# A change to a kernel

A Trainium2 kernel in raw Bass. Each change is traced through the code before it is run; then its result is given, and at the end why.

## The inputs

From the reference program:

~~~python
kernel_name = 'mk_gnn_preln_d2_gnn_r8_4f386d'
_drawn_inputs = setup_inputs
def setup_inputs(seed: int=0):
    np.random.seed(seed)
    _w = jnp.asarray
    def _rec_inputs():
        import jax
        import jax.numpy as jnp
        _gk = jax.random.key(seed)
        x = -0.0005121 + 1.001 * jax.random.normal(jax.random.fold_in(_gk, 1), (12500, 32), jnp.float32)
        src = jax.random.randint(jax.random.fold_in(_gk, 2), (400000,), 0, 12500, jnp.int32)
        dst = jax.random.randint(jax.random.fold_in(_gk, 3), (400000,), 0, 12500, jnp.int32)
        _o = jnp.argsort(dst, stable=True)
        src = src[_o]
        dst = dst[_o]
        edge_attr_32 = -9.77346e-05 + 0.999888 * jax.random.normal(jax.random.fold_in(_gk, 12), (400000, 32), jnp.float32)
        node_vec1 = jax.random.uniform(jax.random.fold_in(_gk, 13), (12500, 1), jnp.float32, 0.0, 0.999991)
        node_vec1_n2 = jax.random.uniform(jax.random.fold_in(_gk, 14), (12500, 1), jnp.float32, 0.0, 0.999991)
        return (x, src, dst, edge_attr_32, node_vec1, node_vec1_n2)
    x, src, dst, edge_attr_32, node_vec1, node_vec1_n2 = _rec_inputs()
    def _L0_gnn_setup():
        import jax, jax.numpy as jnp
        import numpy as np
        N_NODES = 12500
        N_EDGES = 200000
        D_FEAT = 32
        key = jax.random.key(seed)
        k1, k2, k3, k4, k5 = jax.random.split(key, 5)
        src_feats = jax.random.normal(k1, (N_NODES, D_FEAT), dtype=jnp.float32)
        cj = jax.random.uniform(k2, (N_NODES, 1), dtype=jnp.float32)
        ci = jax.random.uniform(k3, (N_NODES, 1), dtype=jnp.float32)
        src_idx = jax.random.randint(k4, (N_EDGES,), 0, N_NODES, dtype=jnp.int32)
        dst_idx = jax.random.randint(k5, (N_EDGES,), 0, N_NODES, dtype=jnp.int32)
        return {'src_feats': src_feats, 'cj': cj, 'ci': ci, 'src_idx': src_idx, 'dst_idx': dst_idx}
    _L0_gnn_all = _L0_gnn_setup()
    _L0_gnn_in = {k: v for k, v in _L0_gnn_all.items() if k in ()}
    del _L0_gnn_all
    def _L1_gnn_setup():
        import jax, jax.numpy as jnp
        import numpy as np
        N_NODES = 6250
        N_EDGES = 200000
        D_FEAT = 32
        key = jax.random.key(seed)
        k1, k2, k3, k4 = jax.random.split(key, 4)
        node_feat = jax.random.normal(k1, (N_NODES, D_FEAT), dtype=jnp.float32)
        edge_feat = jax.random.normal(k2, (N_EDGES, D_FEAT), dtype=jnp.float32)
        eps = jnp.zeros((1,), dtype=jnp.float32)
        src = jax.random.randint(k3, (N_EDGES,), 0, N_NODES, dtype=jnp.int64)
        dst = jax.random.randint(k4, (N_EDGES,), 0, N_NODES, dtype=jnp.int64)
        return {'node_feat': node_feat, 'edge_feat': edge_feat, 'eps': eps, 'src': src, 'dst': dst}
    _L1_gnn_all = _L1_gnn_setup()
    _L1_gnn_in = {k: v for k, v in _L1_gnn_all.items() if k in ('eps',)}
    del _L1_gnn_all
    return {'x': x, 'src': src, 'dst': dst, 'edge_attr_32': edge_attr_32, 'node_vec1': node_vec1, 'node_vec1_n2': node_vec1_n2, 'L1_gnn_eps': _L1_gnn_in['eps']}
def setup_inputs(seed=0):
    import zlib
    import numpy as np
    out = dict(_drawn_inputs(seed))
    spreads = {}
    factors = {}
    for name, (base, spread) in spreads.items():
        noise = np.random.default_rng([zlib.crc32(name.encode()), seed]).standard_normal(out[name].shape)
        drawn = base * np.exp(spread * noise) if base else spread * noise
        out[name] = jnp.asarray(drawn.astype(out[name].dtype))
    for name, factor in factors.items():
        out[name] = (out[name] * factor).astype(out[name].dtype)
    return out
~~~

## The kernel

This version passes the check below. Parts that the changes do not touch are left out, as marked.

~~~python
import concourse.bass as bass
from concourse import mybir
from contextlib import ExitStack
F32 = mybir.dt.float32
I32 = mybir.dt.int32
F16 = mybir.dt.float16
BF16 = mybir.dt.bfloat16
ALU = mybir.AluOpType
ACT = mybir.ActivationFunctionType
AX = mybir.AxisListType.X
LN_EPS = 1e-5
def gnn_two_layers(nc, x, src, dst, edge_attr, node_vec1, node_vec1_n2, eps, out):
    N, F = x.shape
    E = src.shape[0]
    P = 128
    J = 25
    UNITS = E // (P * J)
    SORTED = 3
    BATCHES = -(-UNITS // SORTED)
    LAST = UNITS - (BATCHES - 1) * SORTED
    PADDED = BATCHES * SORTED
    assert E == UNITS * P * J and UNITS <= P and BATCHES % 2 == 0
    ROUNDS = (BATCHES - 6) // 2
    SE = SORTED * J
    NP = 125
    C = N // NP
    CHUNKS = 4
    CC = C // CHUNKS
    assert N == NP * C and C == CHUNKS * CC
    BUCKETS = C // 2
    TILES = 2 * BUCKETS
    CAP = 2 * P
    SLOTS = TILES * P
    GROUP = 10
    HALF = GROUP // 2
    GROUPS = TILES // GROUP
    assert TILES == GROUPS * GROUP and GROUPS % 2 == 0 and GROUP % 2 == 0
    S = 3
    WIDE = S * F
    WS = 128
    WA = 320
    WT = 224
    UP = WA - WT
    Q = P // F
    QN = (P // Q) * C
    KQ = QN // WS
    assert Q * QN >= N and QN == KQ * WS
    ACC = QN + WA
    FARS = Q * KQ
    ROW = F + 1
    LAYERS = 2
    HELPED = CHUNKS - 1
    TO_INTEGER = 1.5 * 2.0 ** 23
    PAD = 10
    assert TILES % PAD == 0
    MESSAGES = 4
# ... lines 57 to 64 left out
    table0 = nc.dram_tensor("table0", (N, WIDE), BF16, kind="Internal").ap()
    table1 = nc.dram_tensor("table1", (N, F), F32, kind="Internal").ap()
    table0_v = table0.rearrange("(p c) f -> p c f", c=C)
    table1_v = table1.rearrange("(p c) f -> p c f", c=C)
    records = nc.dram_tensor("records", (BATCHES * SLOTS + 2 * SE * P, ROW), F32, kind="Internal").ap()
    records_b = records[0:BATCHES * SLOTS, :].rearrange("(b p t) w -> b p (t w)", p=P, t=TILES)
    ctx = ExitStack()
    with ctx:
        def sb(name, shape, dt=F32):
            return ctx.enter_context(nc.sbuf_tensor(name, shape, dt))
        def pb(name, shape, dt=F32):
            return ctx.enter_context(nc.psum_tensor(name, shape, dt))
        def sem(name):
            return ctx.enter_context(nc.semaphore(name))
        ident = sb("ident", [P, P])
        ident16 = sb("ident16", [P, P], F16)
        before = sb("before", [P, P], F16)
# ... lines 82 to 154 left out
        dst_rel = sb("dst_rel", [P, 2, TILES])
        summed = sb("summed", [P, MESSAGES, GROUP, F])
        message = sb("message", [P, J, WIDE], BF16)
        GE = GROUP * P
        SIZES = [2 * 2 * GE, 2 * GROUP * WA, MESSAGES * GROUP * WIDE, 2 * GE]
# ... lines 160 to 163 left out
        def dst_onehot(g, t):
            room = dst_room[:, g % 2, 0:WA] if t == 0 else dst_room[:, g % 2, WA + (t - 1) * WT:WA + t * WT]
            return room if g == 0 and t == 0 else room[:, 0:WT]
        sorted_message = arena[:, starts[2]:starts[2] + SIZES[2]].rearrange("p (k t w) -> p k t w", k=MESSAGES, t=GROUP)
        key_row = arena[0:NP, starts[3]:starts[3] + SIZES[3]].bitcast(F16).rearrange("p (k e) -> p k e", k=2)
        PIECE = CC * F
# ... lines 170 to 182 left out
        BANK = 512
# ... lines 184 to 194 left out
        def per_layer(name):
            return [sem(f"{name}{l}") for l in range(LAYERS)]
        def per_half(name):
            return [sem(f"{name}_{h}") for h in range(2)]
        def per_layer_half(name):
            return [[sem(f"{name}{l}_{h}") for h in range(2)] for l in range(LAYERS)]
# ... lines 201 to 255 left out
        sum_ready = sem("sum_ready")
        first_ready = sem("first_ready")
        left_ready = sem("left_ready")
        second_ready = sem("second_ready")
        message_ready = per_layer("message_ready")
        sorted_done = per_layer("sorted_done")
        sorted_copied = per_layer("sorted_copied")
# ... lines 263 to 282 left out
        def chunk(k):
            return slice(k * CC, (k + 1) * CC)
        def per_node(t, k):
            return t[:, chunk(k)].unsqueeze(2).to_broadcast([NP, CC, F])
        def center(eng, k):
            return eng.tensor_tensor(centered[:, chunk(k), :], xs[:, chunk(k), :], per_node(mean, k), ALU.subtract)
        def add_product(eng, k):
            return eng.tensor_tensor(xs[:, chunk(k), :], xs[:, chunk(k), :], product[k], ALU.add)
        def is_first(b):
            return isinstance(b, int) and b == 0
        def left_after(b):
            return BATCHES - 1 - b if isinstance(b, int) else 2
        def over_batches(eng, body):
            for b in range(2):
                body(b, b, 1)
            with eng.Fori(0, ROUNDS) as r:
                body(r * 2 + 2, 0, r + 2)
                body(r * 2 + 3, 1, r + 2)
            for b in range(2 + 2 * ROUNDS, BATCHES):
                body(b, b % 2, b // 2 + 1)
        def ahead(l, b, h, u, g):
            if 0 <= g < GROUPS:
                return b, h, u, g
            if g >= GROUPS and l == 1 and left_after(b) > 0:
                return b + 1, 1 - h, u + h, g - GROUPS
            return None
        def over_groups(l, b, step):
            for g in range(-3 if l == 0 else -6 if is_first(b) else 0, GROUPS):
                step(g)
        def at_least(eng, semaphore, value):
            if not isinstance(value, int) or value > 0:
                eng.wait_ge(semaphore, value)
        def any_beyond(eng):
            eng.wait_ge(flag_ready, 1)
            return eng.value_load(any_far_i[0:1, 0:1], min_val=0, max_val=1)
        def is_last(b):
            return left_after(b) == 0
        def units_in(b):
            return LAST if is_last(b) else SORTED
        def up(b):
            return 0 if is_last(b) and LAST < SORTED else UP
        def all_units(b, u):
            return SORTED * (u - 1) + units_in(b)
        def batch_units(b):
            return bass.ds(b * SORTED, units_in(b))
        @block.sync
        def _(sp):
            def sp_at_least(semaphore, value):
                if not isinstance(value, int) or value > 0:
                    sp.wait_ge(semaphore, value)
                    sp.sem_inc(loads_begun, 1)
            def load_src_sorted(b, h):
                n = units_in(b)
                sp.dma_start(src_sorted[:, h, 0:n * J].rearrange("p (v j) -> p v j", j=J),
                             src_v[batch_units(b), :, :].rearrange("v p j -> p v j")).then_inc(src_sorted_loaded[h], 16)
            def load_stage(b, h):
                for v in range(units_in(b)):
                    sp.dma_start(stage[:, h, v * J:(v + 1) * J, 0:F],
                                 attr_v[bass.ds(b * SORTED + v, 1), :, :].rearrange("o p (j f) -> (o p) j f", f=F)).then_inc(stage_loaded[h], 16)
            def fill(b, h):
                sp.dma_start(records_b[bass.ds(b, 1), :, :].rearrange("o p (k n) -> (o p) k n", k=TILES // PAD),
                             pad[:].rearrange("p t w -> p (t w)").unsqueeze(1).to_broadcast([P, TILES // PAD, PAD * ROW])).then_inc(padded[h], 16)
            def load_record(l, b, h):
                sp.dma_start(record[:, h, :, :].rearrange("p t w -> p (t w)"),
                             records_b[bass.ds(b, 1), :, :].rearrange("o p n -> (o p) n")).then_inc(record_loaded[l][h], 16)
# ... lines 348 to 362 left out
            def step0(b, h, u):
                left = left_after(b)
                if left >= 2:
                    sp_at_least(scans_ready, b + 1)
                    load_src_sorted(b + 2, h)
                sp_at_least(scattered[h], 16 * J * all_units(b, u))
                sp_at_least(key_rows_ready[0], 2 * GROUPS * (b - 1))
                sp_at_least(dst_onehot_ready[0], GROUPS * (b - 1))
                load_record(0, b, h)
                if left >= 2:
                    load_stage(b + 2, h)
                    fill(b + 2, h)
            over_batches(sp, step0)
            def load_far(l, s):
                sp.dma_start(src_far[:], src_v[bass.ds(s, 1), :, :].rearrange("o p j -> (o p) j")).then_inc(far_loaded[l], 16)
                sp.dma_start(dst_far[:], dst_v[bass.ds(s, 1), :, :].rearrange("o p j -> (o p) j")).then_inc(far_loaded[l], 16)
                if l == 1:
                    sp.dma_start(attr.rearrange("p j f -> p (j f)"),
                                 attr_v[bass.ds(s, 1), :, :].rearrange("o p n -> (o p) n")).then_inc(far_loaded[l], 16)
            def far_loads(l):
                with sp.If(any_beyond(sp) > 0):
                    with sp.Fori(0, UNITS) as s:
                        sp_at_least(far_added[l], s * FARS + 1)
                        load_far(l, s)
                    sp_at_least(far_added[l], UNITS * FARS + 1)
            far_loads(0)
            sp_at_least(key_rows_ready[0], 2 * GROUPS * (BATCHES - 1))
            sp_at_least(dst_onehot_ready[0], GROUPS * (BATCHES - 1))
            load_record(1, 0, 0)
            sp_at_least(key_rows_ready[0], 2 * GROUPS * BATCHES)
            sp_at_least(dst_onehot_ready[0], GROUPS * BATCHES)
            load_record(1, 1, 1)
            def step1(b, h, u):
                left = left_after(b)
                if left >= 2:
                    sp_at_least(key_rows_ready[1], 2 * GROUPS * (b + 1))
                    sp_at_least(dst_onehot_ready[1], GROUPS * (b + 1))
                    sp_at_least(sum_ready, GROUPS * (b + 1))
                    load_record(1, b + 2, h)
            over_batches(sp, step1)
            far_loads(1)
        @block.gpsimd
        def _(pool):
            pool.memset(zero[:], 0.0).then_inc(ln_eps_ready, 1)
            pool.memset(ln_eps[:], LN_EPS).then_inc(ln_eps_ready, 1)
            pool.memset(ident[:], 0.0).then_inc(pool_steps, 1)
            pool.memset(before[:], 0.5).then_inc(pool_steps, 1)
            pool.iota(bucket_iota[:], pattern=[[1, BUCKETS], [0, J]], base=0, channel_multiplier=0,
                      allow_small_or_imprecise_dtypes=True).then_inc(consts_ready, 1)
            pool.memset(not_first[:], 1.0).then_inc(pool_steps, 1)
            pool.wait_ge(pool_steps, 3)
            pool.affine_select(out=ident[:], in_=ident[:], compare_op=ALU.not_equal, fill=1.0, base=0,
                               pattern=[[-1, P]], channel_multiplier=1).then_inc(ident_ready, 1)
            pool.memset(not_first[:, :, 0:1], 0.0).then_inc(consts_ready, 1)
            pool.affine_select(out=before[:], in_=before[:], compare_op=ALU.is_ge, fill=-0.5, base=-1,
                               pattern=[[1, P]], channel_multiplier=-1).then_inc(consts_ready, 1)
            pool.memset(halves[:], 0.5).then_inc(consts_ready, 1)
            pool.memset(less_halves[:], -0.5).then_inc(consts_ready, 1)
            pool.iota(batch_start[:], pattern=[[SLOTS, BATCHES]], base=-TILES, channel_multiplier=0,
                      allow_small_or_imprecise_dtypes=True).then_inc(consts_ready, 1)
            pool.iota(trash[:], pattern=[[SE * P, 2], [P, SE]], base=BATCHES * SLOTS, channel_multiplier=1,
                      allow_small_or_imprecise_dtypes=True).then_inc(consts_ready, 1)
            pool.iota(window_iota[:], pattern=[[1, WA]], base=0, channel_multiplier=0,
                      allow_small_or_imprecise_dtypes=True).then_inc(consts_ready, 1)
            pool.iota(row_key[:], pattern=[[P, 2]], base=0, channel_multiplier=1,
                      allow_small_or_imprecise_dtypes=True).then_inc(consts_ready, 1)
            pool.iota(far_start[:], pattern=[[WS, FARS]], base=0, channel_multiplier=0,
                      allow_small_or_imprecise_dtypes=True).then_inc(consts_ready, 1)
            def scatter(b, h, u):
                pool.wait_ge(ranked, b + 1)
                pool.wait_ge(stage_loaded[h], 16 * all_units(b, u))
                pool.wait_ge(padded[h], 16 * u)
                pool.sem_inc(scatters_begun, 1)
                for e in range(units_in(b) * J):
                    pool.indirect_dma_start(
                        records, bass.IndirectOffsetOnAxis(ap=place_i[:, h, e:e + 1], axis=0),
                        stage[:, h, e, :], None).then_inc(scattered[h], 16)
            over_batches(pool, scatter)
            def far_gathers(l):
                with pool.If(any_beyond(pool) > 0):
                    pool.wait_ge(table_stored[l], 16 * CHUNKS)
                    with pool.Fori(0, UNITS) as s:
                        pool.wait_ge(far_loaded[l], (32 if l == 0 else 48) * (s + 1))
                        pool.sem_inc(gathers_begun, 1)
                        for j in range(J):
                            pool.indirect_dma_start(
                                message[:, j, :] if l == 0 else rows[:, j, :], None, table0 if l == 0 else table1,
                                bass.IndirectOffsetOnAxis(ap=src_far[:, j:j + 1], axis=0)).then_inc(far_gathered[l], 16)
            far_gathers(0)
            for k in range(HELPED):
                pool.wait_ge(product_ready, k + 1)
                add_product(pool, k).then_inc(x1_ready, 1)
                pool.wait_ge(mean_ready, k + 1)
                center(pool, k).then_inc(centered_ready, 1)
            far_gathers(1)
        @block.scalar
        def _(act):
            act.wait_ge(ln_eps_ready, 2)
            nc.scalar.activation(root_eps[:], ln_eps[:], ACT.Sqrt)
            def square(l, k):
                if l == 0 or k < HELPED:
                    act.wait_ge(centered_ready, l * CHUNKS + k + 1)
                else:
                    act.wait_ge(last_centered, 1)
                nc.scalar.activation(squares[k], centered[:, chunk(k), :], ACT.Square).then_inc(squares_ready, 1)
            def deviation(l, k):
                act.wait_ge(var_ready, l * CHUNKS + k + 1)
                nc.scalar.activation(std[:, chunk(k)], sumsq[:, chunk(k)], ACT.Sqrt, bias=ln_eps[0:NP, 0:1],
                                     scale=1.0 / F).then_inc(std_ready, 1)
            def table_part1(l, k):
                act.wait_ge(table_ready, l * CHUNKS + k + 1)
                if l == 1 and k == 0:
                    act.wait_ge(table_stored[0], 16 * CHUNKS)
                nc.scalar.activation(parts[:, chunk(k), 0:F], centered[:, chunk(k), :], ACT.Copy).then_inc(part1_ready, 1)
            def store_table(l, k):
                if l == 0:
                    act.wait_ge(parts_ready, k + 1)
                    act.dma_start(table0_v[:, chunk(k), :], parts[:, chunk(k), :]).then_inc(table_stored[0], 16)
                else:
                    act.wait_ge(table_ready, CHUNKS + k + 1)
                    act.dma_start(table1_v[:, chunk(k), :], centered[:, chunk(k), :]).then_inc(table_stored[1], 16)
            def copy_prefix(b):
                act.wait_ge(prefix_ready, b + 1)
                nc.scalar.activation(prefix16[:, 0:units_in(b) * BUCKETS], prefix[:, 0:units_in(b) * BUCKETS], ACT.Copy).then_inc(prefix_copied, 1)
            def clear_acc(l):
                if l == 0:
                    act.wait_ge(keys_built, 2)
                else:
                    act.wait_ge(nodes_ready, CHUNKS)
                nc.scalar.activation(acc[:], zero[:, 0:1].to_broadcast([P, ACC]), ACT.Copy).then_inc(acc_zeroed, 1)
            for l in range(LAYERS):
                def node_rows():
                    for i in range(CHUNKS + 3):
                        if 0 <= i - 2 < CHUNKS:
                            deviation(l, i - 2)
                        if i < CHUNKS:
                            square(l, i)
                        if 0 <= i - 3 < CHUNKS:
                            if l == 1:
                                store_table(l, i - 3)
                            table_part1(l, i - 3)
                    if l == 0:
                        for k in range(CHUNKS):
                            store_table(l, k)
                def copy_keys(b, h, u, g):
                    nth = GROUPS * b + g
                    for k in range(2):
                        act.wait_ge(key_rows_ready[l], 2 * nth + k + 1)
                        if k == 0:
                            at_least(act, src_onehot_ready[l], 2 * nth - 2)
                        nc.scalar.activation(key_row[:, g % 2, k * HALF * P:(k + 1) * HALF * P],
                                             key_rows[k][0:NP, 0:HALF * P], ACT.Copy).then_inc(key_rows_copied[l], 1)
                def copy_candidates(b, h, u, g):
                    nth = GROUPS * b + g
                    at_least(act, sorted_done[l], nth - 3)
                    for k in range(2):
                        act.wait_ge(candidates_ready[l], 2 * nth + k + 1)
                        nc.scalar.activation(
                            sorted_message[:, (2 * h + g) % MESSAGES, k * HALF:(k + 1) * HALF, :],
                            candidates[k][:, 0:HALF * WIDE].rearrange("p (t w) -> p t w", t=HALF), ACT.Copy).then_inc(message_ready[l], 1)
                def first_part(b, h, u, g):
                    nth = GROUPS * b + g
                    at_least(act, sorted_done[l], nth - 3)
                    act.wait_ge(sum_ready, nth + 1)
                    nc.scalar.activation(sorted_message[:, (2 * h + g) % MESSAGES, :, 0:F], summed[:, (2 * h + g) % MESSAGES, :, :],
                                         ACT.Relu).then_inc(first_ready, 1)
                def second_part(b, h, u, g):
                    act.wait_ge(left_ready, GROUPS * b + g + 1)
                    nc.scalar.activation(sorted_message[:, (2 * h + g) % MESSAGES, :, F:2 * F], summed[:, (2 * h + g) % MESSAGES, :, :],
                                         ACT.Copy).then_inc(second_ready, 1)
                def copy_sorted(b, h):
                    act.wait_ge(sorted_done[l], GROUPS * (b + 1))
                    at_least(act, sorted_joined_ready[l], b)
                    nc.scalar.activation(sorted_sums[:], sorted_agg[h][0:WIDE, 0:WA], ACT.Copy).then_inc(sorted_copied[l], 1)
                if l == 0:
# ... lines 538 to 545 left out
                def step0(b, h, u):
                    if left_after(b) >= 2:
                        copy_prefix(b + 2)
                    def group(g):
                        if ahead(l, b, h, u, g + 3):
                            copy_keys(*ahead(l, b, h, u, g + 3))
                        if ahead(l, b, h, u, g + 2):
                            copy_candidates(*ahead(l, b, h, u, g + 2))
                    over_groups(l, b, group)
                    copy_sorted(b, h)
                def step1(b, h, u):
                    def group(g):
                        if ahead(l, b, h, u, g + 2):
                            second_part(*ahead(l, b, h, u, g + 2))
                        if ahead(l, b, h, u, g + 3):
                            first_part(*ahead(l, b, h, u, g + 3))
                        if g == 0 and not is_first(b):
                            copy_sorted(b - 1, 1 - h)
                        if ahead(l, b, h, u, g + 6):
                            copy_keys(*ahead(l, b, h, u, g + 6))
                    over_groups(l, b, group)
                over_batches(act, step0 if l == 0 else step1)
                if l == 1:
                    copy_sorted(BATCHES - 1, (BATCHES - 1) % 2)
# ... lines 570 to 581 left out
        def _(pe):
# ... lines 583 to 585 left out
            def prefixes(b):
                pe.wait_ge(scans_ready, b + 1)
                n = units_in(b)
                for v in range(n):
                    for w in range(n):
                        last = nc.tensor.matmul(prefix[:, v * BUCKETS:(v + 1) * BUCKETS],
                                                before[:] if w == v else halves[:] if w < v else less_halves[:],
                                                counts[:, w, J - 1:BUCKETS * J:J], start=(w == 0), stop=(w == n - 1))
                last.then_inc(prefix_ready, 1)
# ... lines 595 to 598 left out
            for l in range(LAYERS):
                def turn_keys(b, h, u, g):
                    nth = GROUPS * b + g
                    if g == 0:
                        pe.wait_ge(record_loaded[l][h], 16 * u)
                    for k in range(2):
                        at_least(pe, key_rows_copied[l], 2 * nth - 1 + k if not (isinstance(nth, int) and nth == 0) else 0)
                        for t in range(HALF):
                            tile = g * GROUP + k * HALF + t
                            column = record16[:, h, tile, 2 * F:2 * F + 1].to_broadcast([P, NP])
                            last = nc.tensor.transpose(key_rows[k][0:NP, t * P:(t + 1) * P], column, ident16[:])
                        last.then_inc(key_rows_ready[l], 1)
                def pick(b, h, u, g):
                    nth = GROUPS * b + g
                    if isinstance(nth, int) and nth == 0:
                        pe.wait_ge(parts_ready, (l + 1) * CHUNKS)
                    pe.wait_ge(src_onehot_ready[l], 2 * nth + 2)
                    if l == 0:
                        for k in range(2):
                            at_least(pe, message_ready[l], 2 * nth - 1 + k if not (isinstance(nth, int) and nth == 0) else 0)
                            for t in range(HALF):
                                tile = k * HALF + t
# ... lines 621 to 626 left out
                    else:
                        at_least(pe, sum_ready, nth - 1)
                        for tile in range(GROUP):
                            bucket = (g * GROUP + tile) // 2
# ... lines 631 to 636 left out
                def products(b, h, u, g):
                    nth = GROUPS * b + g
                    agg = sorted_agg[h][0:WIDE, 0:WA]
                    if g == 0:
                        at_least(pe, sorted_copied[l], b - 1)
                    pe.wait_ge(dst_onehot_ready[l], nth + 1)
                    pe.wait_ge(message_ready[l], 2 * nth + 2 if l == 0 else nth + 1)
                    for t in range(GROUP):
                        into = agg if g == 0 and t == 0 else agg[:, up(b) * (t % 2):up(b) * (t % 2) + WT]
                        last = nc.tensor.matmul(into, sorted_message[:, (2 * h + g) % MESSAGES, t, :],
                                                dst_onehot(g, t), start=(g == 0 and t == 0),
                                                stop=(g == GROUPS - 1 and t == GROUP - 1))
                    last.then_inc(sorted_done[l], 1)
                def join_sorted(b):
                    pe.wait_ge(sorted_copied[l], b + 1)
                    if not is_first(b):
                        pe.wait_ge(acc_added[l], b)
                    nc.tensor.matmul(sorted_joined, join[:], sorted_sums[:], start=True, stop=True).then_inc(sorted_joined_ready[l], 1)
                def step0(b, h, u):
                    if left_after(b) >= 2:
                        prefixes(b + 2)
                    def group(g):
                        if ahead(l, b, h, u, g + 3):
                            turn_keys(*ahead(l, b, h, u, g + 3))
                        if g >= 0:
                            products(b, h, u, g)
                        if ahead(l, b, h, u, g + 2):
                            pick(*ahead(l, b, h, u, g + 2))
                    over_groups(l, b, group)
                    join_sorted(b)
                    if is_last(b):
                        pe.wait_ge(most_ready, 1)
                        nc.tensor.transpose(most_ps, most[:], ident[:]).then_inc(most_turned, 1)
                def step1(b, h, u):
                    def group(g):
                        if ahead(l, b, h, u, g + 6):
                            turn_keys(*ahead(l, b, h, u, g + 6))
                        if ahead(l, b, h, u, g + 4):
                            pick(*ahead(l, b, h, u, g + 4))
                        if g >= 0:
                            products(b, h, u, g)
                        if g == 1 and not is_first(b):
                            join_sorted(b - 1)
                    over_groups(l, b, group)
                over_batches(pe, step0 if l == 0 else step1)
                if l == 1:
                    join_sorted(BATCHES - 1)
# ... lines 684 to 701 left out
        def _(dve):
            steps = [0]
            def link(ins):
                steps[0] += 1
                ins.then_inc(dve_steps, 1)
                dve.wait_ge(dve_steps, steps[0])
            def mean_of(l, k):
                link(nc.vector.reduce_sum(sums[:, chunk(k)], xs[:, chunk(k), :], AX))
                last = nc.vector.tensor_scalar(mean[:, chunk(k)], sums[:, chunk(k)], 1.0 / F, None, ALU.mult)
                if l == 1 and k < HELPED:
                    last.then_inc(mean_ready, 1)
                else:
                    link(last)
                    center(nc.vector, k).then_inc(centered_ready if l == 0 else last_centered, 1)
            def sum_squares(l, k):
                dve.wait_ge(squares_ready, l * CHUNKS + k + 1)
                nc.vector.reduce_sum(sumsq[:, chunk(k)], squares[k], AX).then_inc(var_ready, 1)
            def table_rows(l, k):
                dve.wait_ge(std_ready, l * CHUNKS + k + 1)
                link(nc.vector.reciprocal(rstd[:, chunk(k)], std[:, chunk(k)]))
                if l == 0:
                    link(nc.vector.tensor_tensor(rstd[:, chunk(k)], rstd[:, chunk(k)], cj[:, chunk(k)], ALU.mult))
                nc.vector.scalar_tensor_tensor(centered[:, chunk(k), :], centered[:, chunk(k), :], 0.0,
                                               per_node(rstd, k), ALU.max, ALU.mult).then_inc(table_ready, 1)
            def table_parts(l, k):
                dve.wait_ge(part1_ready, l * CHUNKS + k + 1)
                part = [parts[:, chunk(k), i * F:(i + 1) * F] for i in range(S)]
                left = left_over[k % len(left_over)]
                link(nc.vector.tensor_tensor(left, centered[:, chunk(k), :], part[0], ALU.subtract))
                link(nc.vector.tensor_copy(part[1], left))
                nc.vector.tensor_tensor(part[2], left, part[1], ALU.subtract).then_inc(parts_ready, 1)
            def node_rows(l):
                for i in range(CHUNKS + 3):
                    if l == 0 and i == 0:
                        dve.wait_ge(small_loaded, 48)
                    if i < CHUNKS:
                        sum_squares(l, i)
                    if 0 <= i - 1 < CHUNKS:
                        table_rows(l, i - 1)
                    if 0 <= i - 2 < CHUNKS:
                        table_parts(l, i - 2)
            RANK1 = 8 + SORTED + 2 * SORTED - 1
            def rank_within(b, h, u):
# ... lines 745 to 747 left out
                def step(ins):
                    nth[0] += 1
                    ins.then_inc(rank1_steps, 1)
                    dve.wait_ge(rank1_steps, b * RANK1 + nth[0])
                dve.wait_ge(src_sorted_loaded[h], 16 * u)
                sources = src_sorted[:, h, 0:w]
                step(nc.vector.tensor_scalar(scaled[:, 0:w], sources, 1.0 / C, 0.5 / C - 0.5, ALU.mult, ALU.add))
                step(nc.vector.tensor_scalar(row_of[:, 0:w], scaled[:, 0:w], TO_INTEGER, TO_INTEGER, ALU.add, ALU.subtract))
                step(nc.vector.scalar_tensor_tensor(col_of[:, 0:w], row_of[:, 0:w], -float(C), sources, ALU.mult, ALU.add))
                step(nc.vector.tensor_scalar(scaled[:, 0:w], col_of[:, 0:w], 0.5, -0.25, ALU.mult, ALU.add))
                step(nc.vector.tensor_scalar(bucket_of[:, 0:w], scaled[:, 0:w], TO_INTEGER, TO_INTEGER, ALU.add, ALU.subtract))
                step(nc.vector.tensor_copy(bucket16[:, 0:w], bucket_of[:, 0:w]))
                step(nc.vector.scalar_tensor_tensor(odd[:, 0:w], bucket_of[:, 0:w], -2.0, col_of[:, 0:w], ALU.mult, ALU.add))
# ... lines 761 to 774 left out
            def rank_all(b, h, u):
# ... lines 776 to 778 left out
                def step(ins):
                    nth[0] += 1
                    ins.then_inc(rank2_steps, 1)
                    dve.wait_ge(rank2_steps, b * RANK2 + nth[0])
# ... lines 783 to 795 left out
                step(nc.vector.tensor_scalar(r, r, P + 0.25, TO_INTEGER, ALU.add, ALU.add))
                step(nc.vector.tensor_scalar(r, r, TO_INTEGER, None, ALU.subtract))
                step(nc.vector.tensor_scalar(q, r, float(TILES), batch_start[:, bass.ds(b, 1)], ALU.mult, ALU.add))
                step(nc.vector.scalar_tensor_tensor(q2, bucket_of[:, 0:w], 2.0, q, ALU.mult, ALU.add))
# ... lines 800 to 802 left out
                step(nc.vector.tensor_scalar(outside[:, 0:w], tile_rel[:, 0:w], float(WT), None, ALU.is_ge))
                step(nc.vector.scalar_tensor_tensor(outside[:, 0:w], tile_rel[:, 0:w], 0.0, outside[:, 0:w], ALU.is_lt, ALU.max))
                step(nc.vector.scalar_tensor_tensor(bad, r, 1.0, outside[:, 0:w], ALU.is_lt, ALU.max))
                step(nc.vector.scalar_tensor_tensor(bad, r, float(CAP + 1), bad, ALU.is_ge, ALU.max))
                step(nc.vector.tensor_tensor(q2, q, trash[:, h, 0:w], ALU.subtract))
                step(nc.vector.tensor_tensor(q2, q2, bad, ALU.mult))
                at_least(dve, scattered[h], 16 * SE * (u - 1))
                nc.vector.tensor_tensor(place_i[:, h, 0:w], q, q2, ALU.subtract)
                nc.vector.tensor_copy(stage16[:, h, 0:w, 2 * F], src_key[:, 0:w])
                nc.vector.tensor_copy(stage16[:, h, 0:w, 2 * F + 1], tile_rel[:, 0:w])
# ... lines 813 to 831 left out
            def destination_keys(some):
                n = len(range(UNITS)[some])
                link(nc.vector.tensor_tensor(key[:, some, :], dst_all[:, some, :],
                                             base[:, some].unsqueeze(2).to_broadcast([P, n, J]), ALU.subtract))
                under = under_start[:, 0:n * J].rearrange("p (s j) -> p s j", j=J)
                link(nc.vector.tensor_scalar(under, key[:, some, :], 0.0, 16384.0, ALU.is_lt, ALU.mult))
                link(nc.vector.tensor_tensor(key[:, some, :], key[:, some, :], under, ALU.max))
            dve.wait_ge(dst0_loaded, 16)
            destination_keys(slice(0, SORTED))
            rank_all(0, 0, 1)
            for k in range(CHUNKS):
                dve.wait_ge(x_loaded[k], 16)
                mean_of(0, k)
            dve.wait_ge(dst_loaded, 16)
            destination_keys(slice(SORTED, UNITS))
            dve.sem_inc(keys_built, 2)
            rank_within(1, 1, 1)
            node_rows(0)
            rank_all(1, 1, 1)
            link(nc.vector.tensor_scalar(eps1[:], eps_in[:], 1.0, None, ALU.add))
            link(nc.vector.tensor_scalar(quarter_of[:], batch_base[:], float(QN), None, ALU.is_ge))
            for q in range(2, Q):
                link(nc.vector.scalar_tensor_tensor(quarter_of[:], batch_base[:], float(q * QN), quarter_of[:], ALU.is_ge, ALU.add))
            link(nc.vector.scalar_tensor_tensor(in_quarter[:], quarter_of[:], -float(QN), batch_base[:], ALU.mult, ALU.add))
            link(nc.vector.tensor_copy(local_i[:], in_quarter[:]))
            link(nc.vector.tensor_scalar(mine[:], quarter_of[:], quarter[:, 0:1], None, ALU.is_equal))
            dve.wait_ge(consts_ready, 10)
            dve.wait_ge(ident_ready, 1)
            nc.vector.tensor_copy(ident16[:], ident[:]).then_inc(dve_consts, 1)
            link(nc.vector.reduce_sum(join32[:], ident[0:WIDE, 0:WIDE].rearrange("k (s f) -> k f s", s=S), AX))
            nc.vector.tensor_copy(join[:].rearrange("k (q f) -> k q f", q=Q), join32[:].unsqueeze(1).to_broadcast([WIDE, Q, F])).then_inc(dve_consts, 1)
            nc.vector.memset(shift[:, 0:F], 0.0).then_inc(dve_consts, 1)
            nc.vector.tensor_copy(shift[:, F:P], ident[:, 0:P - F]).then_inc(dve_consts, 1)
            for q in range(Q):
                link(nc.vector.tensor_scalar(quarter_is[:, q:q + 1], quarter[:], float(q), None, ALU.is_equal))
            for l in range(LAYERS):
                def src_onehots(b, h, u, g):
                    nth = GROUPS * b + g
                    dve.wait_ge(key_rows_copied[l], 2 * nth + 2)
                    at_least(dve, candidates_ready[l], 2 * nth - 2 if l == 0 else nth - 1)
                    for o in range(2):
                        nc.vector.tensor_scalar(src_onehot[:, g % 2, o, :], key_row[:, g % 2, :], row_key[0:NP, o:o + 1],
                                                None, ALU.is_equal).then_inc(src_onehot_ready[l], 1)
                        if l == 0:
                            dve.wait_ge(src_onehot_ready[l], 2 * nth + o + 1)
                def dst_onehots(b, h, u, g):
                    nth = GROUPS * b + g
                    if g == 0:
                        dve.wait_ge(record_loaded[l][h], 16 * u)
                        nc.vector.tensor_copy(dst_rel[:, h, :], record16[:, h, :, 2 * F + 1]).then_inc(dst_rel_ready[l], 1)
                        dve.wait_ge(dst_rel_ready[l], b + 1)
                    at_least(dve, sorted_done[l], nth - 1)
                    run = 3
                    for t in range(GROUP):
                        tile = g * GROUP + t
                        last = nc.vector.tensor_scalar(dst_onehot(g, t), window_iota[:, 0:WA if tile == 0 else WT], dst_rel[:, h, tile:tile + 1],
                                                       None, ALU.is_equal)
                        if l == 0 and t % run == run - 1 and t < GROUP - 1:
                            last.then_inc(dst_paused[l], 1)
                            dve.wait_ge(dst_paused[l], nth * ((GROUP - 1) // run) + t // run + 1)
                    last.then_inc(dst_onehot_ready[l], 1)
                def add_attr(b, h, u, g):
                    nth = GROUPS * b + g
                    dve.wait_ge(candidates_ready[1], nth + 1)
                    if g == 0:
                        dve.wait_ge(record_loaded[1][h], 16 * u)
                    nc.vector.tensor_tensor(summed[:, (2 * h + g) % MESSAGES, :, :], candidates[g % 2][:, 0:GROUP * F].rearrange("p (t f) -> p t f", f=F),
                                            record[:, h, g * GROUP:(g + 1) * GROUP, 0:F], ALU.add).then_inc(sum_ready, 1)
                def after_first(b, h, u, g):
                    dve.wait_ge(first_ready, GROUPS * b + g + 1)
                    nc.vector.scalar_tensor_tensor(summed[:, (2 * h + g) % MESSAGES, :, :], summed[:, (2 * h + g) % MESSAGES, :, :], 0.0,
                                                   sorted_message[:, (2 * h + g) % MESSAGES, :, 0:F], ALU.max, ALU.subtract).then_inc(left_ready, 1)
                def third_part(b, h, u, g):
                    dve.wait_ge(second_ready, GROUPS * b + g + 1)
                    m = sorted_message[:, (2 * h + g) % MESSAGES, :, :]
                    nc.vector.tensor_tensor(m[:, :, 2 * F:3 * F], summed[:, (2 * h + g) % MESSAGES, :, :], m[:, :, F:2 * F],
                                            ALU.subtract).then_inc(message_ready[1], 1)
                def far_windows():
                    for j in range(J):
                        last = nc.vector.tensor_scalar(far_onehots[:, j, :], window_iota[:, 0:WS], far_key[:, j:j + 1], None, ALU.is_equal)
                    return last
                def add_sorted(b):
                    first = dve.value_load(local_i[0:1, bass.ds(b, 1)], min_val=0, max_val=QN - 1)
                    dve.wait_ge(sorted_joined_ready[l], b + 1)
                    if is_first(b):
                        dve.wait_ge(acc_zeroed, l + 1)
                    else:
                        dve.wait_ge(acc_added[l], b)
                    window = acc[:, bass.ds(first, WA)]
                    nc.vector.scalar_tensor_tensor(window, sorted_joined, mine[:, bass.ds(b, 1)], window, ALU.mult, ALU.add).then_inc(acc_added[l], 1)
                def step0(b, h, u):
                    if left_after(b) >= 2:
                        rank_within(b + 2, h, u + 1)
                    if is_last(b):
                        dve.wait_ge(ranked, BATCHES)
                        nc.vector.reduce_max(most[:], key[:].rearrange("p s j -> p (s j)"), AX).then_inc(most_ready, 1)
                    def group(g):
                        if ahead(l, b, h, u, g + 1):
                            dst_onehots(*ahead(l, b, h, u, g + 1))
                        if ahead(l, b, h, u, g + 3):
                            src_onehots(*ahead(l, b, h, u, g + 3))
                    over_groups(l, b, group)
                    if left_after(b) >= 2:
                        rank_all(b + 2, h, u + 1)
                    add_sorted(b)
                    if is_last(b):
                        dve.wait_ge(most_turned, 1)
                        link(nc.vector.reduce_max(any_far[:], most_ps, AX))
                        nc.vector.tensor_scalar(any_far_i[:], any_far[:], float(WS), None, ALU.is_ge).then_inc(flag_ready, 1)
                def step1(b, h, u):
                    def group(g):
                        if ahead(l, b, h, u, g + 1):
                            third_part(*ahead(l, b, h, u, g + 1))
                        if ahead(l, b, h, u, g + 2):
                            after_first(*ahead(l, b, h, u, g + 2))
                        if ahead(l, b, h, u, g + 3):
                            add_attr(*ahead(l, b, h, u, g + 3))
                        if g == 2 and not is_first(b):
                            add_sorted(b - 1)
                        if ahead(l, b, h, u, g + 1):
                            dst_onehots(*ahead(l, b, h, u, g + 1))
                        if ahead(l, b, h, u, g + 5):
                            src_onehots(*ahead(l, b, h, u, g + 5))
                    over_groups(l, b, group)
                if l == 1:
                    node_rows(1)
                    link(nc.vector.scalar_tensor_tensor(xs[:], centered, eps1[:, 0:1], xs[:], ALU.mult, ALU.add))
                over_batches(dve, step0 if l == 0 else step1)
                if l == 1:
                    add_sorted(BATCHES - 1)
                dve.wait_ge(acc_added[l], BATCHES)
                with dve.If(any_beyond(dve) > 0):
                    dve.wait_ge(table_stored[l], 16 * CHUNKS)
                    dve.sem_inc(far_added[l], 1)
                    with dve.Fori(0, UNITS) as s:
                        dve.wait_ge(far_loaded[l], (32 if l == 0 else 48) * (s + 1))
                        keys = key[:, bass.ds(s, 1), :].rearrange("p o j -> p (o j)")
                        nc.vector.tensor_scalar(far[:], keys, float(WS), None, ALU.is_ge).then_inc(far_steps[l], 1)
                        dve.wait_ge(far_steps[l], 2 * s + 1)
                        nc.vector.scalar_tensor_tensor(far_dst[:], dst_far[:], 1.0, far[:], ALU.add, ALU.mult).then_inc(far_steps[l], 1)
                        if l == 1:
                            dve.wait_ge(far_gathered[l], 16 * J * (s + 1))
                            nc.vector.tensor_tensor(attr, attr, rows, ALU.add).then_inc(far_sum, 1)
                            dve.wait_ge(far_first, s + 1)
                            nc.vector.scalar_tensor_tensor(attr, attr, 0.0, message[:, :, 0:F],
                                                           ALU.max, ALU.subtract).then_inc(far_left, 1)
                            dve.wait_ge(far_second, s + 1)
                            nc.vector.tensor_tensor(message[:, :, 2 * F:3 * F], attr, message[:, :, F:2 * F],
                                                    ALU.subtract).then_inc(far_message, 1)
                        with dve.Fori(0, Q) as q:
                            with dve.Fori(0, KQ) as k:
                                done = s * FARS + q * KQ + k
                                dve.wait_ge(far_steps[l], 2 * s + 2)
                                nc.vector.tensor_scalar(far_key[:], far_dst[:], far_start[:, bass.ds(q * KQ + k, 1)], 1.0,
                                                        ALU.subtract, ALU.subtract).then_inc(far_key_ready[l], 1)
                                dve.wait_ge(far_key_ready[l], done + 1)
                                far_windows().then_inc(far_onehot[l], 1)
                                dve.wait_ge(far_agg[l], done + 1)
                                nc.vector.tensor_copy(far_sums[:], far_total).then_inc(far_copied[l], 1)
                                dve.wait_ge(far_joined[l], done + 1)
                                dve.wait_ge(far_added[l], done + 1)
                                window = acc[:, bass.ds(k * WS, WS)]
                                nc.vector.scalar_tensor_tensor(window, far_spread, quarter_is[:, bass.ds(q, 1)], window,
                                                               ALU.mult, ALU.add).then_inc(far_added[l], 1)
                    dve.wait_ge(far_added[l], UNITS * FARS + 1)
                dve.sem_inc(acc_final, 1)
                dve.wait_ge(carry_ready, l + 1)
                link(nc.vector.tensor_tensor(acc[:, 0:WA], acc[:, 0:WA], sorted_joined, ALU.add))
                def read_nodes(k):
                    turned = acc[:, 0:QN].rearrange("p (r c) -> p c r", c=C)[:, chunk(k), :]
                    nc.vector.transpose(nodes[k], turned).then_inc(nodes_ready, 1)
# ... lines 1003 to 1022 left out
_INS = ['x', 'src', 'dst', 'edge_attr_32', 'node_vec1', 'node_vec1_n2', 'L1_gnn_eps']
def kernel(**inputs):
# ... lines 1025 to 1029 left out
    for name in _INS:
        a = np.ascontiguousarray(inputs[name])
        arrays[f"in_{name}"] = a
        args.append(nc.dram_tensor(f"in_{name}", a.shape, mybir.dt.from_np(a.dtype), kind="ExternalInput").ap())
    out = nc.dram_tensor("out", inputs['x'].shape, F32, kind="ExternalOutput").ap()
# ... lines 1035 to 1038 left out
~~~

## The check

Each version is built for the chip and then run in the instruction-level simulator with its race detector on. The run must end, and the outputs must be finite and agree with the reference within bounds. A version can fail by a data race, a semaphore race, a deadlock, NaN or inf, wrong values, a read of memory that it has not written, or a refusal by the build. The simulator fills memory that was never written with NaN and refuses most reads of bytes that still belong to an earlier tile.

## Change 1, to the kernel above

~~~diff
--- before.py
+++ after.py
@@ -454,6 +454,23 @@
                 add_product(pool, k).then_inc(x1_ready, 1)
                 pool.wait_ge(mean_ready, k + 1)
                 center(pool, k).then_inc(centered_ready, 1)
+            def step1(b, h, u):
+                def after_first(b, h, u, g):
+                    pool.wait_ge(first_ready, GROUPS * b + g + 1)
+                    pool.scalar_tensor_tensor(summed[:, (2 * h + g) % MESSAGES, :, :], summed[:, (2 * h + g) % MESSAGES, :, :], 0.0,
+                                              sorted_message[:, (2 * h + g) % MESSAGES, :, 0:F], ALU.max, ALU.subtract).then_inc(left_ready, 1)
+                def third_part(b, h, u, g):
+                    pool.wait_ge(second_ready, GROUPS * b + g + 1)
+                    m = sorted_message[:, (2 * h + g) % MESSAGES, :, :]
+                    pool.tensor_tensor(m[:, :, 2 * F:3 * F], summed[:, (2 * h + g) % MESSAGES, :, :], m[:, :, F:2 * F],
+                                       ALU.subtract).then_inc(message_ready[1], 1)
+                def group(g):
+                    if ahead(1, b, h, u, g + 1):
+                        third_part(*ahead(1, b, h, u, g + 1))
+                    if ahead(1, b, h, u, g + 2):
+                        after_first(*ahead(1, b, h, u, g + 2))
+                over_groups(1, b, group)
+            over_batches(pool, step1)
             far_gathers(1)
         @block.scalar
         def _(act):
@@ -897,15 +914,6 @@
                         dve.wait_ge(record_loaded[1][h], 16 * u)
                     nc.vector.tensor_tensor(summed[:, (2 * h + g) % MESSAGES, :, :], candidates[g % 2][:, 0:GROUP * F].rearrange("p (t f) -> p t f", f=F),
                                             record[:, h, g * GROUP:(g + 1) * GROUP, 0:F], ALU.add).then_inc(sum_ready, 1)
-                def after_first(b, h, u, g):
-                    dve.wait_ge(first_ready, GROUPS * b + g + 1)
-                    nc.vector.scalar_tensor_tensor(summed[:, (2 * h + g) % MESSAGES, :, :], summed[:, (2 * h + g) % MESSAGES, :, :], 0.0,
-                                                   sorted_message[:, (2 * h + g) % MESSAGES, :, 0:F], ALU.max, ALU.subtract).then_inc(left_ready, 1)
-                def third_part(b, h, u, g):
-                    dve.wait_ge(second_ready, GROUPS * b + g + 1)
-                    m = sorted_message[:, (2 * h + g) % MESSAGES, :, :]
-                    nc.vector.tensor_tensor(m[:, :, 2 * F:3 * F], summed[:, (2 * h + g) % MESSAGES, :, :], m[:, :, F:2 * F],
-                                            ALU.subtract).then_inc(message_ready[1], 1)
                 def far_windows():
                     for j in range(J):
                         last = nc.vector.tensor_scalar(far_onehots[:, j, :], window_iota[:, 0:WS], far_key[:, j:j + 1], None, ALU.is_equal)
@@ -940,10 +948,6 @@
                         nc.vector.tensor_scalar(any_far_i[:], any_far[:], float(WS), None, ALU.is_ge).then_inc(flag_ready, 1)
                 def step1(b, h, u):
                     def group(g):
-                        if ahead(l, b, h, u, g + 1):
-                            third_part(*ahead(l, b, h, u, g + 1))
-                        if ahead(l, b, h, u, g + 2):
-                            after_first(*ahead(l, b, h, u, g + 2))
                         if ahead(l, b, h, u, g + 3):
                             add_attr(*ahead(l, b, h, u, g + 3))
                         if g == 2 and not is_first(b):
~~~

### Trace

1. The hunks in order.
- Hunk 1 adds `step1` to the Pool block between the `center(pool, k)` loop and `far_gathers(1)`. It holds `after_first` (reads and writes `summed`, reads part 0 of `sorted_message`, waits `first_ready`, increments `left_ready`) and `third_part` (reads `summed` and part 1, writes part 2, waits `second_ready`, increments `message_ready[1]`). Per group the order is third_part(g+1), after_first(g+2).
- Hunk 2 removes those two functions from the DVE block.
- Hunk 3 removes their calls from DVE `step1`, leaving add_attr(g+3), add_sorted, dst_onehots(g+1), src_onehots(g+5).

2. Constants. N = 12500 and NP = 125 give C = 100, BUCKETS = 50, TILES = 100, GROUPS = 10. UNITS = 400000/3200 = 125, BATCHES = 42, ROUNDS = 18, LAST = 2. MESSAGES = 4, slot `(2 * h + g) % MESSAGES`. With nth = 10b+g, groups nth and nth+4 share a slot, also across a batch boundary: b=0 g=8 has slot 0, and b=1 g=2 has (2+2)%4 = 0.

3. Are the new operands legal for Pool? `summed` comes from `sb(...)` and `sorted_message` is a view of `arena`, used as an SBUF operand by the ACT copies and as matmul stationary data, so it is SBUF. No PSUM operand is given to Pool; the PSUM read of `candidates` stays in `add_attr` on DVE. `tensor_tensor` is already run by Pool in `center`. Whether Pool takes `scalar_tensor_tensor` the Trainium skill does not say; nothing printed refuses it, and a small risk stays.

4. Does the data reach Pool? after_first(n) waits `first_ready` n+1. ACT increments that after `act.wait_ge(sum_ready, nth + 1)`, so the add_attr(n) write has landed. third_part(n) waits `second_ready` n+1, which ACT reaches only after `left_ready` n+1, so Pool's own write of `summed` is complete through a semaphore. The Trainium skill (GPSIMD Engine Reference) warns that Pool instructions are no barrier between cores; here both ops stay on their own partitions and the semaphore chain closes the read anyway.

5. Are the counts right? Each of `left_ready` and `message_ready[1]` has one producer in this phase, one increment per group, 420 in total. PE `products` waits `nth + 1` for l = 1, matching. In a Fori round b is symbolic and both sides form `GROUPS * b + g + 1` alike. No semaphore gains a second competing source.

6. Can it deadlock? First batch: g=-6 to -4 give Pool nothing except where ahead is non-negative; at g=-3 DVE runs add_attr(0), ACT first_part(0) at its own g=-3, Pool after_first(0) at g=-2, ACT second_part(0) at g=-2, Pool third_part(0) at g=-1, PE products(0) at g=0. Pool reaches the loop after `product_ready` and `mean_ready`, which DVE supplies before its own layer-1 `step1`; the deciding product lines are partly left out, but the same waits stood before this loop. DVE no longer waits on ACT's parts here, so no cycle appears.

7. Is the message slot safe? first_part(n) waits `sorted_done` n-3, so products(n-4) has finished before part 0 of the slot is rewritten. third_part(n) follows first_part(n) by semaphore, so its write of part 2 is also after products(n-4).

8. Is the `summed` slot safe? add_attr(n+4) on DVE overwrites what third_part(n) reads. Formerly both stood on DVE in program order. Now a semaphore path from third_part(n) to add_attr(n+4) is needed. add_attr(n+4) is issued at DVE g=n+1 with only `candidates_ready[1]` n+5 (and the record wait at g=0).
- PE path: pick(n+4) runs at PE g=n, before products(n) in the same group. The last products before it is n-1, which waits `message_ready` n. That covers third_part(n-1), not third_part(n). `at_least(pe, sum_ready, nth - 1)` concerns DVE only.
- DVE path through dst: at g=n, dst_onehots(n+1) waits `sorted_done` n, again products(n-1).
- DVE path through src: at g=n, src_onehots(n+5) waits the copy of keys n+5. ACT issues copy_keys(n+5) at its g=n-1, after second_part(n+1), which waits `left_ready` n+2. Pool increments that with after_first(n+1), at Pool g=n-1, behind third_part(n). Each Q7 core serves its share in order, so that increment follows third_part(n).
So a middle trip is ordered, through src_onehots(n+5).

9. Does that path exist in the last trips? Take b=41, h=1, where `ahead` returns None for g >= 10. The last add_attr is g=9, nth 419, at DVE g=6, slot (2+9)%4 = 3. The earlier user is g=5, nth 415, slot (2+5)%4 = 3. The path needs src_onehots(10) at DVE g=5, but `ahead(l, b, h, u, 10)` is None since `left_after(41)` is 0. The last src_onehots is g=9 at DVE g=4; its key copy is at ACT g=3, after second_part(5), which waits `left_ready` 416, given by after_first(5) at Pool g=3, behind third_part(4). third_part(5) is issued at Pool g=4, later.

10. Do other waits close it at that place? DVE g=5: add_attr(8) waits pick(8) at PE g=4, after products(3). dst_onehots(6) waits `sorted_done` 415, i.e. products up to nth 414, so third_part up to g=4. DVE g=6: add_attr(9) waits `candidates_ready` 420; pick(9) at PE g=5 precedes products(5) and follows products(4), `message_ready` 415. add_sorted at g=2 and join_sorted at g=1 are earlier still. The matmul lines of pick are partly left out; the printed waits do not reach third_part(5). Nothing orders Pool's read of `summed` slot 3 by third_part(415) against DVE's write by add_attr(419).

11. Other readers of `summed` in the tail: second_part(5) on ACT at g=3 precedes copy_keys(9) there, so src_onehots(9) orders it. after_first(5) is covered by the same `left_ready` 416. Only third_part(5) is open. The record reload waits `sum_ready` and `candidates` reuse waits `sum_ready`, both still incremented by add_attr. After the loop, `add_sorted(41)` follows the join, which follows every products, so later DVE work is safe.

12. Weighing. One write-after-read pair across Pool and DVE stands without any happens-before path, at the last group of the last batch, on every schedule. Real timing may well keep the values right, but a detector that goes by order should report it. The lesser risk is a refusal of the Pool `scalar_tensor_tensor`. Forecast: a data race on `summed`.

Verdict before the run: it fails with a data race (chance of passing: 14 in 100).

### Result

The version was refused by the build.

~~~text
ValueError: I-2336: Engine Pool is invalid for TensorScalarPtr instruction. Must be DVE. A scalar_tensor_tensor runs only on the Vector engine (DVE), and the compiler refuses the program. Use nc.vector.scalar_tensor_tensor
  line 472, in step1: over_groups(1, b, group)
  line 311, in over_groups: step(g)
  line 471, in group: after_first(*ahead(1, b, h, u, g + 2))
  line 460, in after_first: pool.scalar_tensor_tensor(summed[:, (2 * h + g) % MESSAGES, :, :], summed[:, (2 * h + g) % MESSAGES, :, :], 0.0,
~~~

## Trying a fix

The build refuses `pool.scalar_tensor_tensor` in the Pool block's `after_first`: message line 460, reached through lines 471, 311 and 472. Change 1 put that instruction on Pool, and the message allows it only on the Vector engine; step 3 had left it as a small risk. A repair that keeps the work on Pool has to compute max(summed, 0) minus part 0 with instructions Pool takes. Two `tensor_tensor` calls keep the work on Pool, where moving it back to DVE would undo half the change. The second reads what the first wrote, so a semaphore must stand between them. `third_part` is a plain `tensor_tensor`. The refusal also hides the race of steps 8 to 10: `third_part(415)` reads slot 3 while `add_attr(419)` may write it. `add_attr(n)` must wait until `message_ready[1]` reaches n-3, which covers every batch.

~~~diff
--- before.py
+++ after.py
@@ -257,4 +257,5 @@
         first_ready = sem("first_ready")
         left_ready = sem("left_ready")
+        raised_ready = sem("raised_ready")
         second_ready = sem("second_ready")
         message_ready = per_layer("message_ready")
@@ -458,6 +459,9 @@
                 def after_first(b, h, u, g):
                     pool.wait_ge(first_ready, GROUPS * b + g + 1)
-                    pool.scalar_tensor_tensor(summed[:, (2 * h + g) % MESSAGES, :, :], summed[:, (2 * h + g) % MESSAGES, :, :], 0.0,
-                                              sorted_message[:, (2 * h + g) % MESSAGES, :, 0:F], ALU.max, ALU.subtract).then_inc(left_ready, 1)
+                    flat = summed[:, (2 * h + g) % MESSAGES, :, :].rearrange("p t f -> p (t f)")
+                    pool.tensor_tensor(flat, flat, zero[:, 0:1].to_broadcast([P, GROUP * F]), ALU.max).then_inc(raised_ready, 1)
+                    pool.wait_ge(raised_ready, GROUPS * b + g + 1)
+                    pool.tensor_tensor(summed[:, (2 * h + g) % MESSAGES, :, :], summed[:, (2 * h + g) % MESSAGES, :, :],
+                                       sorted_message[:, (2 * h + g) % MESSAGES, :, 0:F], ALU.subtract).then_inc(left_ready, 1)
                 def third_part(b, h, u, g):
                     pool.wait_ge(second_ready, GROUPS * b + g + 1)
@@ -911,4 +915,5 @@
                     nth = GROUPS * b + g
                     dve.wait_ge(candidates_ready[1], nth + 1)
+                    at_least(dve, message_ready[1], nth - 3)
                     if g == 0:
                         dve.wait_ge(record_loaded[1][h], 16 * u)
~~~

Both replacements are `tensor_tensor`, which Pool already runs in `center`, and `raised_ready` orders the second after the first at one count per group. The new DVE wait orders `third_part(n-4)` before `add_attr(n)`; it closes no cycle, since Pool issues that part at g=n-5 and DVE waits at g=n-3. New risks are ALU.max on Pool, the flattened broadcast of `zero`, one more semaphore against an unprinted total, and an arena overlap in left-out lines. Passing is likelier than not. Chance of passing: 77 in 100.

The patched version was refused by the build.

~~~text
AssertionError: tensor_tensor on nc.gpsimd: max with in0 dt.float32, in1 dt.float32 and out dt.float32 has no Pool-engine datapath: with a floating-point out the Pool engine runs only pow, or add, subtract and mult on floating-point inputs (neuron-cc: NCC_IBIR766 "the Pool engine only supports pow/add/subtract/mult for float TensorTensor", or NCC_IXCG966 / NCC_IXCG083 when in0 is a 32- or 64-bit integer); use nc.vector.tensor_tensor
  line 476, in step1: over_groups(1, b, group)
  line 312, in over_groups: step(g)
  line 475, in group: after_first(*ahead(1, b, h, u, g + 2))
  line 462, in after_first: pool.tensor_tensor(flat, flat, zero[:, 0:1].to_broadcast([P, GROUP * F]), ALU.max).then_inc(raised_ready, 1)
~~~

### A second try, on top of the first

The first try's cause held, but its patch fell short. The refusal of `scalar_tensor_tensor` is gone, yet line 462, the new `tensor_tensor` with `ALU.max` in `after_first`, is refused in turn. The message says that Pool, with a floating-point output, runs only pow, or add, subtract and mult on floating-point inputs. Change 1 moved a max to an engine that cannot take it in this form, and the patch kept it there. In this patch the max therefore leaves Pool, while both subtractions stay. ACT fits: `first_part` already applies `ACT.Relu` to this slot of `summed`. A second Relu behind it can write the slot in place in fp32 and carry `first_ready`, for which `after_first` already waits. `raised_ready` then has no use. The wait on `message_ready[1]` stays, because no run has reached the race.

~~~diff
--- before.py
+++ after.py
@@ -257,5 +257,4 @@
         first_ready = sem("first_ready")
         left_ready = sem("left_ready")
-        raised_ready = sem("raised_ready")
         second_ready = sem("second_ready")
         message_ready = per_layer("message_ready")
@@ -459,7 +458,4 @@
                 def after_first(b, h, u, g):
                     pool.wait_ge(first_ready, GROUPS * b + g + 1)
-                    flat = summed[:, (2 * h + g) % MESSAGES, :, :].rearrange("p t f -> p (t f)")
-                    pool.tensor_tensor(flat, flat, zero[:, 0:1].to_broadcast([P, GROUP * F]), ALU.max).then_inc(raised_ready, 1)
-                    pool.wait_ge(raised_ready, GROUPS * b + g + 1)
                     pool.tensor_tensor(summed[:, (2 * h + g) % MESSAGES, :, :], summed[:, (2 * h + g) % MESSAGES, :, :],
                                        sorted_message[:, (2 * h + g) % MESSAGES, :, 0:F], ALU.subtract).then_inc(left_ready, 1)
@@ -547,4 +543,6 @@
                     act.wait_ge(sum_ready, nth + 1)
                     nc.scalar.activation(sorted_message[:, (2 * h + g) % MESSAGES, :, 0:F], summed[:, (2 * h + g) % MESSAGES, :, :],
+                                         ACT.Relu)
+                    nc.scalar.activation(summed[:, (2 * h + g) % MESSAGES, :, :], summed[:, (2 * h + g) % MESSAGES, :, :],
                                          ACT.Relu).then_inc(first_ready, 1)
                 def second_part(b, h, u, g):
~~~

Pool is left with two float subtractions, which the message permits, and ACT repeats a function it already runs. The in-place write follows the read of the same slot, and `first_ready` still rises once per group. Slot reuse stays closed by the `message_ready[1]` wait. What remains is how the detector treats an ACT write without its own increment, and an overlap in `arena` hidden by left-out lines. Both look small. Chance of passing: 84 in 100.

The patched version passed the check.

The run confirms both refusals gone and no race found; the patched version was not run on a chip. It cures the fault for the check. The try 1 cause offered two `tensor_tensor` calls as "instructions Pool takes"; only the subtract is. ACT gains one activation per group, the max leaves Pool, and `add_attr` may not overlap `third_part` four groups back. No run tested that wait alone. The run found no race over `arena` on the paths it took, though part of that layout stands in left-out lines.

## Why change 1 failed

One rule of the build, from the first message, decides change 1: `scalar_tensor_tensor` belongs to the Vector engine. A second, from the second message, decides try 1: what Pool accepts of a floating-point `tensor_tensor` depends on its operation, so subtract passes and max does not. Before the change `after_first` stood on DVE, which takes the fused instruction. The race behind the refusal rests on a third rule: a write that reuses a slot needs a path from another engine's last read of it. Formerly `third_part` stood on DVE ahead of the `add_attr` that reuses its slot, and the waits on `sum_ready` (ACT) and `first_ready` (DVE) between them gave that path.

On a chip. The build refuses this version, so no program exists and nothing reaches a chip.

The trace in hindsight. Step 3 went wrong. It closed with "nothing printed refuses it, and a small risk stays". It left the legality of `scalar_tensor_tensor` open but weighed the risk as small, with only `tensor_tensor` in `center` to go by, a different instruction. The printed code gave a warning: every `scalar_tensor_tensor` is issued through `nc.vector`, and the printed Pool compute is `tensor_tensor`, `memset`, `iota` and `affine_select`. Step 12 then ranked the race above the refusal, although a refusal by the build comes before any simulated run. Try 1 repeated the slip one level down: `center` subtracts and `add_product` adds, which shows nothing of max.

The race of steps 8 to 10 recounts correctly. In batch 41, `add_attr` for nth 419 and `third_part` for nth 415 share slot 3, and the printed waits reach only `message_ready` 415, one short of the 416 that `third_part` for 415 gives. No version with `third_part` on Pool and without the new wait was simulated. The patched version does not have the race: `nth - 3` is 416 there.

To carry over. When a change moves an instruction to another engine, check that exact instruction, with its ALU operation and dtypes, on that engine before its ordering: `tensor_tensor` subtracting on Pool shows neither that `scalar_tensor_tensor` runs there nor that `tensor_tensor` with max does.
